# A change to a kernel

A Trainium2 kernel in Tile. Each change is traced through the code before it is run; then its result is given, and at the end why.

## The inputs

From the reference program:

~~~python
kernel_name = 'mk_xattn_seq_d2_seqx_r4_71e0de'
~~~

The reference program's inputs, by name, type and shape:

~~~text
x: float32 [1, 2048, 256]
ctx_1024: float32 [1, 1601, 256]
mask_1x1xSxS_ik0: int32 [1, 1, 2048, 2048]
L0_xattn_attn_qkv_w: float32 [256, 768]
L0_xattn_attn_qkv_b: float32 [768]
L0_xattn_attn_proj_w: float32 [256, 256]
L0_xattn_attn_proj_b: float32 [256]
L0_xattn_crs_qkv_w: float32 [256, 768]
L0_xattn_crs_qkv_b: float32 [768]
L0_xattn_crs_proj_w: float32 [256, 256]
L0_xattn_crs_proj_b: float32 [256]
L0_xattn_mlp_fc1_w: float32 [256, 1024]
L0_xattn_mlp_fc1_b: float32 [1024]
L0_xattn_mlp_fc2_w: float32 [1024, 256]
L0_xattn_mlp_fc2_b: float32 [256]
L0_xattn_ada_w: float32 [256, 2304]
L0_xattn_ada_b: float32 [2304]
L1_xattn_sa_qw: float32 [256, 256]
L1_xattn_sa_qb: float32 [256]
L1_xattn_sa_kw: float32 [256, 256]
L1_xattn_sa_kb: float32 [256]
L1_xattn_sa_vw: float32 [256, 256]
L1_xattn_sa_vb: float32 [256]
L1_xattn_sa_ow: float32 [256, 256]
L1_xattn_sa_ob: float32 [256]
L1_xattn_ca_qw: float32 [256, 256]
L1_xattn_ca_qb: float32 [256]
L1_xattn_ca_kw: float32 [256, 256]
L1_xattn_ca_kb: float32 [256]
L1_xattn_ca_vw: float32 [256, 256]
L1_xattn_ca_vb: float32 [256]
L1_xattn_ca_ow: float32 [256, 256]
L1_xattn_ca_ob: float32 [256]
L1_xattn_w1: float32 [256, 1024]
L1_xattn_b1: float32 [1024]
L1_xattn_w2: float32 [1024, 256]
L1_xattn_b2: float32 [256]
L1_xattn_g1: float32 [256]
L1_xattn_be1: float32 [256]
L1_xattn_g2: float32 [256]
L1_xattn_be2: float32 [256]
L1_xattn_g3: float32 [256]
L1_xattn_be3: float32 [256]
~~~

## The kernel

This version passes the check below. Parts that the changes do not touch are left out, as marked.

~~~python
import math
from contextlib import ExitStack
import numpy as np
import concourse.bass as bass
import concourse.tile as tile
from concourse import bacc, mybir
from concourse.bass_utils import run_bass_kernel_spmd
from concourse.masks import make_identity
from concourse._compat import with_exitstack
F32 = mybir.dt.float32
F32R = mybir.dt.float32r
BF16 = mybir.dt.bfloat16
I32 = mybir.dt.int32
AF = mybir.ActivationFunctionType
ALU = mybir.AluOpType
AX = mybir.AxisListType
PSUM = bass.MemoryType.PSUM
DRAM = bass.MemoryType.DRAM
P = 128
D = 256
H = 16
HD = 16
NG = 4
S = 2048
SC = 1601
DFF = 1024
BLK = 512
NB = S // BLK
TPB = BLK // P
SCALE = 0.25
MASKED = -float(2**60)
PH = 32
ONE = HD
VW = HD + 1
GW = 4 * VW
NP = H // 2
SLOT = S // 2
ST = SLOT // P
ORDER = ((0, 1, 2, 3), (2, 3, 0, 1), (2, 3, 0, 1), (2, 3, 0, 1))
KEYS = (((0, 1), (2, 3)), ((0, 1), (2, 3)), ((2, 3), (0, 1)), ((0, 1), (2, 3)))
CTX = ((0, 512), (512, 384), (896, 512), (1408, 193))
SPLIT = ORDER[2][0]
EB = 5
WB = 5
HB = 8
AHEAD = 4
SPACING = 0.75
COLUMNS = 6
def key_rows(st, n):
    return CTX[n][1] if st == 3 else BLK
def slot_rows(st, slot):
    return sum(key_rows(st, n) for n in KEYS[st][slot])
def slots_of(st, b):
    return ((b // 2,), (1 - b // 2,), (0, 1), (0, 1))[st]
@with_exitstack
def two_layers(ctx: ExitStack, tc: tile.TileContext, a: dict, out: bass.AP):
    nc = tc.nc
    def pool(name, bufs=1, **kw):
        return ctx.enter_context(tc.tile_pool(name=name, bufs=bufs, **kw))
# ... lines 60 to 64 left out
    sb = pool("sb")
    ps = pool("ps", space=PSUM)
    dr = pool("dr", space=DRAM)
    small = [1]
    streaming = [False]
    unfinished: list = []
    def flush(banks):
        for entry in [e for e in unfinished if e[0] in banks]:
            if entry in unfinished:
                unfinished.remove(entry)
            while entry[1]:
                entry[1].pop(0)()
    def big_ps(dtype=F32):
        flush((None,))
        return ps.tile([P, 2, BLK], dtype, tag="s", bufs=3, name="s_ps")
    def one_ps(dtype=F32, n=None):
        n = small[0] if n is None else n
        flush((n,))
        return ps.tile([P, BLK], dtype, tag=f"m{n}", bufs=1, name=f"m{n}_ps")
    BANK = "bank"
    def piece(*steps):
        yield BANK
        if streaming[0]:
            n = small[0]
            m = one_ps(n=n)
        else:
            n = None
            while len([e for e in unfinished if e[0] is None]) > 2:
                flush_one()
            m = ps.tile([P, 2, BLK], F32, tag="s", bufs=3, name="s_ps")[:, 0, :]
        left = [lambda f=f: f(m) for f in steps[1:]]
        entry = (n, left)
        unfinished.append(entry)
        steps[0](m)
        while left:
            yield 1 if len(left) > 1 else 0
            if left:
                left.pop(0)()
        if entry in unfinished:
            unfinished.remove(entry)
    def flush_one():
        entry = next(e for e in unfinished if e[0] is None)
        unfinished.remove(entry)
        while entry[1]:
            entry[1].pop(0)()
    made = sb.tile([P, P], F32, tag="half", bufs=3, name="made")
    make_identity(nc, made)
    identR = sb.tile([P, P], F32R, tag="identR", name="identR")
    nc.vector.tensor_copy(identR, made)
    ident = identR.bitcast(F32)
    ident16 = sb.tile([P, P], BF16, tag="ident16", name="ident16")
    nc.vector.tensor_copy(ident16, ident)
    minus_half = sb.tile([P, TPB], F32, tag="minus_half", name="minus_half")
    nc.gpsimd.memset(minus_half, -0.5)
    negpad = sb.tile([P, TPB, P], F32R, tag="negpad", name="negpad")
    zero = sb.tile([P, TPB, P], F32, tag="half", bufs=3, name="zero")
    nc.gpsimd.memset(zero, 0.0)
    nc.vector.tensor_copy(negpad, zero)
    sel = sb.tile([P, 2, P], F32R, tag="sel", name="sel")
    for i in range(2):
        col = sb.tile([P, 1], F32, tag=f"col{i}", name="col")
        v = ident.rearrange("p (c x) -> p c x", c=2)[:, :, 2 * i : 2 * i + 2]
        nc.vector.tensor_reduce(col, v, AX.XY, ALU.add)
        nc.vector.tensor_copy(sel[:, i, :], col.to_broadcast([P, P]))
    kT: list = [[None, None] for _ in range(NG)]
    V: list = [[None, None] for _ in range(NG)]
    for g in range(NG):
        for s in range(2):
            kT[g][s] = sb.tile([P, 2, SLOT], F32R, tag=f"kT{g}{s}", name="kT")
            V[g][s] = sb.tile([P, ST * GW + HD], F32, tag=f"V{g}{s}", name="V")
            nc.gpsimd.memset(V[g][s][:, ST * GW :], 0.0)
    def load_x(t, src):
        nc.sync.dma_start(t, src)
    def x_in(b):
        return a["x"][b * BLK : (b + 1) * BLK, :].rearrange("(t p) d -> p t d", p=P)
    def along(row, n=TPB, parts=P):
        return row.unsqueeze(1).to_broadcast([parts, n, D])
    def stage(shape, dtype=F32, name="t"):
        return sb.tile(shape, dtype, tag="stage", bufs=2, name=name)
    def half(shape, dtype=F32, name="half"):
        return sb.tile(shape, dtype, tag="half", bufs=3, name=name)
    def hidden(shape, dtype=F32, name="hid"):
        return sb.tile(shape, dtype, tag="hidden", bufs=HB, name=name)
    mod_dr = dr.tile([2, 9 * D], F32, tag="mod", name="mod_dr")
    def load_rows(first, n, gate=None):
        t = sb.tile([P, 3, D], F32, tag="rows", bufs=2, name="rows")
        nc.sync.dma_start(
            t[:, :n, :], a["rows"][:, first * D : (first + n) * D].partition_broadcast(P)
        )
        if gate is not None:
            at = (gate * 3 + 2) * D
            for h in range(2):
                nc.sync.dma_start(
                    t[:, 1 + h, :], mod_dr[h : h + 1, at : at + D].partition_broadcast(P)
                )
        return t
# ... lines 161 to 163 left out
    def load_attn(n, raw_tile, between=None):
        w = a[f"w_attn{n}"]
        t = sb.tile([P, 2, 2, 2, P], F32, tag="w_qk", name="w_qk")
        for k in range(2):
            raw = raw_tile()
            nc.sync.dma_start(raw, w[:, k * 2 * BLK : (k + 1) * 2 * BLK])
            src = raw.rearrange("p (w g c i r) -> p w c g i r", w=2, g=NG, c=2, i=2)
            for qk in range(2):
                for c in range(2):
                    nc.gpsimd.tensor_copy(
                        t[:, k, qk, c, :].rearrange("p (g i d) -> p g i d", g=NG, i=2),
                        src[:, qk, c, :, :, :HD],
                    )
        if between is not None:
            between()
        wv = sb.tile([P, 2, D], F32, tag="w_v", name="w_v")
        nc.sync.dma_start(wv, w[:, 2048:2560].rearrange("p (k c) -> p k c", k=2))
        bv = sb.tile([P, D], F32, tag="bv", name="bv")
        nc.sync.dma_start(bv, a["rows"][:, n * D : (n + 1) * D].partition_broadcast(P))
        weights[n] = t, wv, bv
    def load_output(n):
        t = outputs[n] = sb.tile([P, 2, D], F32, tag="w_p", name="w_p")
        nc.sync.dma_start(t, a[f"w_attn{n}"][:, 2560:].rearrange("p (k c) -> p k c", k=2))
    def load_mlp(i):
        t = []
        for n in range(4):
            t.append(sb.tile([P, 1024], F32, tag="w_mlp", bufs=WB, name="w_mlp"))
            nc.sync.dma_start(t[n], a[f"w_mlp{i}"][:, n * 1024 : (n + 1) * 1024])
        return t[:2], [v.rearrange("p (f c) -> p f c", c=D) for v in t[2:]]
    c2 = hidden([2, D], name="c2")
    nc.sync.dma_start(c2, a["ctx"][0:2, :])
    ada = []
    def load_ada(n0):
        n = min(BLK, 9 * D - n0)
        ada_b = hidden([2, BLK], name="ada_b")
        nc.sync.dma_start(ada_b[:, :n], a["ada_b"][:, n0 : n0 + n].partition_broadcast(2))
        w = sb.tile([P, 2, BLK], F32, tag="e", bufs=EB, name="ada_w")
        nc.sync.dma_start(w[:, :, :n], a["ada_w"][:, :, n0 : n0 + n])
        ada.append((n0, n, w, ada_b))
    load_ada(0)
    first_x = [stage([P, TPB, D], name="xn") for _ in range(2)]
    load_x(first_x[0], x_in(0))
    qkb = sb.tile([P, 4, 2, 2], F32, tag="qkb", name="qkb")
    src = a["cols"][:, :32].rearrange("(c i r) (t w g) -> g i c r t w", c=2, i=2, t=4, w=2)
    qkb_loads = []
    for g in range(NG):
        for i in range(2):
            at = (2 * g + i) * HD
            for c in range(2):
                qkb_loads.append((qkb[at : at + HD, :, :, c], src[g, i, c, :HD]))
    def second_loads():
        load_x(first_x[1], x_in(1))
        for to, x in qkb_loads:
            nc.sync.dma_start(to, x)
    load_attn(
        0, lambda: sb.tile([P, 2 * BLK], F32, tag="q", bufs=3, name="w_raw"), second_loads
    )
    for n0 in range(BLK, 9 * D, BLK):
        load_ada(n0)
    cols = sb.tile([P, 16], F32, tag="cols", name="cols")
    nc.sync.dma_start(cols, a["cols"][:, 32:])
    sc2 = hidden([2, D], name="sc2")
    nc.scalar.activation(sc2, c2, AF.Silu)
    m = one_ps()
    for k in range(2):
        nc.tensor.transpose(m[:, 2 * k : 2 * k + 2], sc2[:, k * P : (k + 1) * P], ident[:2, :2])
    cT = sb.tile([P, 2, 2], F32, tag="cT", name="cT")
    nc.vector.tensor_copy(cT.rearrange("p k t -> p (k t)"), m[:, :4])
    by_column = one_ps(n=0)
    modc = sb.tile([P, 3, 2, 2, 2], F32, tag="modc", name="modc")
    def modulation(m, n0, n, w, ada_b):
        for k in range(2):
            nc.tensor.matmul(
                m[:2, :n], lhsT=cT[:, k, :], rhs=w[:, k, :n], start=k == 0, stop=k == 1
            )
    def store_modulation(m, n0, n, w, ada_b):
        mod = hidden([2, BLK], name="mod")
        nc.vector.tensor_tensor(mod[:, :n], m[:2, :n], ada_b[:, :n], ALU.add)
        nc.sync.dma_start(mod_dr[:, n0 : n0 + n], mod[:, :n])
        mods[n0] = mod
    mods: dict = {}
    def turn_modulation(n0, n, *_):
        mod = mods[n0]
        for v in range(n // D):
            wt = n0 // D + v
            if wt % 3 < 2:
                for k in range(2):
                    i = (wt // 3 * 2 + wt % 3) * 2 + k
                    at = v * D + k * P
                    nc.tensor.transpose(
                        by_column[:, 2 * i : 2 * i + 2], mod[:, at : at + P], ident[:2, :2]
                    )
    def take_columns(w):
        v = modc[:, w, :, :, :].rearrange("p t k h -> p (t k h)")
        nc.vector.tensor_copy(v, by_column[:, 8 * w : 8 * w + 8])
        nc.vector.tensor_scalar(v[:, 4:], v[:, 4:], 1.0, None, ALU.add)
    m = one_ps()
    for f in (modulation, store_modulation):
        f(m, *ada[0])
    turn_modulation(*ada[0])
    take_columns(0)
    def other_modulations():
        for last, n in zip(ada, ada[1:]):
            def product(m, last=last, n=n):
                modulation(m, *n)
                if last[0]:
                    turn_modulation(*last)
            yield from piece(product, lambda m, n=n: store_modulation(m, *n))
        yield 0
        turn_modulation(*ada[-1])
        for w in (1, 2):
            take_columns(w)
    done: set = set()
    keys_dr: dict = {}
    values_dr: dict = {}
    queries_dr: dict = {}
    xs: dict = {}
    def normalize(dst, src, eps):
        mv = sb.tile([P, TPB, 2], F32, tag="mv", bufs=2, name="mv")
        rs = sb.tile([P, TPB], F32, tag="rs", bufs=2, name="rs")
        st = sb.tile([P, TPB, 6], F32, tag="bn", bufs=2, name="bn")
        for i in range(TPB):
            nc.vector.bn_stats(st[:, i, :], src[:, i, :])
        yield 1
        for i in range(TPB):
            nc.vector.bn_aggr(mv[:, i, :], st[:, i, :])
        ve = sb.tile([P, TPB], F32, tag="ve", bufs=2, name="ve")
        nc.vector.tensor_scalar(ve, mv[:, :, 1], eps, None, ALU.add)
        nc.gpsimd.tensor_tensor(rs, ve, minus_half, ALU.pow)
        yield 1
        for i in range(TPB):
            nc.vector.tensor_scalar(
                dst[:, i, :], src[:, i, :], mv[:, i, 0:1], rs[:, i : i + 1],
                ALU.subtract, ALU.mult,
            )
        yield 1
    def transposed(src, n=BLK, mod=None, tag="hT"):
        hT = sb.tile([P, 2, BLK], F32, tag=tag, name="hT")
        even = n + n % 2
        def turn(m, k):
            for i in range((n + P - 1) // P):
                r = min(P, n - i * P)
                nc.tensor.transpose(
                    m[:, i * P : i * P + r], src[:r, i, k * P : (k + 1) * P], ident[:r, :r]
                )
        def take(m, k):
            dst = hT[:, k, :n]
            on_act = k == 0 or streaming[0]
            if mod is not None:
                shift = modc[:, mod[0], 0, k, mod[1] : mod[1] + 1]
                scale = modc[:, mod[0], 1, k, mod[1] : mod[1] + 1]
                if on_act:
                    nc.scalar.activation(dst, m[:, :n], AF.Identity, bias=shift, scale=scale)
                else:
                    nc.vector.tensor_scalar(dst, m[:, :n], scale, shift, ALU.mult, ALU.add)
            elif on_act:
                nc.scalar.copy(dst, m[:, :n])
            else:
                nc.vector.tensor_copy(dst, m[:, :n])
            if even > n:
                nc.vector.tensor_copy(hT[:, k, n:even], hT[:, k, n - 1 : n])
        for k in range(2):
            yield from piece(lambda m, k=k: turn(m, k), lambda m, k=k: take(m, k))
        return hT
    def halves(st, w, hT, b, n):
        wqk = weights[st][0]
        if w:
            slot = 0 if b in KEYS[st][0] else 1
            at = KEYS[st][slot].index(b) * BLK
            if (st, slot) not in keys_dr:
                keys_dr[st, slot] = dr.tile([2, 2, P, SLOT], F32, tag="k", bufs=8, name="k_dr")
            d = keys_dr[st, slot][:, :, :, at : at + BLK]
        else:
            d = queries_dr[st, b] = dr.tile(
                [2, 2, P, BLK], F32, tag="q", bufs=4 * NB, name="q_dr"
            )
        def product(m, c):
            for k in range(2):
                nc.tensor.matmul(
                    m[:, :n], lhsT=wqk[:, k, w, c, :], rhs=hT[:, k, :n], start=k == 0, stop=k == 1
                )
        def split(m, c):
            hi, lo = half([P, BLK], F32R, name="hi"), half([P, BLK], F32R, name="lo")
            bias = qkb[:, st, w, c : c + 1]
            nc.scalar.activation(hi[:, :n], m[:, :n], AF.Identity, bias=bias)
            nc.vector.scalar_tensor_tensor(
                lo[:, :n], m[:, :n], bias, hi[:, :n].bitcast(F32), ALU.add, ALU.subtract
            )
            for i, t in enumerate((hi, lo)):
                nc.sync.dma_start(d[c, i, :, :n], t[:, :n].bitcast(F32))
        for c in range(2):
            yield from piece(lambda m, c=c: product(m, c), lambda m, c=c: split(m, c))
        if not w:
            done.add(("q", st, b))
    def values(st, hT, b, n):
        _, wv, bv = weights[st]
        t = stage([P, TPB, H * VW], name="v")
        by_head = t.rearrange("p t (h d) -> p t h d", h=H)
        nc.gpsimd.memset(by_head[:, :, :, HD:], 1.0)
        d = dr.tile([P, TPB, H * VW], F32, tag="v", bufs=4 * NB, name="v_dr")
        spans = [(i, min(P, n - i * P)) for i in range((n + P - 1) // P)]
        def product(m, two):
            for j, (i, r) in enumerate(two):
                for k in range(2):
                    nc.tensor.matmul(
                        m[:r, j * D : (j + 1) * D], lhsT=hT[:, k, i * P : i * P + r],
                        rhs=wv[:, k, :], start=k == 0, stop=k == 1,
                    )
        def add(m, two):
            full = [i for i, r in two if r == P]
            rest = [i for i, r in two if r < P]
            for r, ii, j in ((P, full, 0), (two[-1][1], rest, len(full))):
                if ii:
                    nc.vector.tensor_tensor(
                        by_head[:r, ii[0] : ii[0] + len(ii), :, :HD],
                        m[:r, j * D : (j + len(ii)) * D].rearrange(
                            "p (t h d) -> p t h d", t=len(ii), h=H
                        ),
                        along(bv[:r], len(ii), r).rearrange("p t (h d) -> p t h d", h=H),
                        ALU.add,
                    )
        for i in range(0, len(spans), 2):
            two = spans[i : i + 2]
            yield from piece(
                lambda m, two=two: product(m, two), lambda m, two=two: add(m, two)
            )
        full = n // P
# ... lines 391 to 394 left out
    def keys_and_values(st, hT, b, n=BLK):
        yield from halves(st, 1, hT, b, n + n % 2)
        done.add(("keys", st, b))
        yield from values(st, hT, b, n)
        done.add(("values", st, b))
    def project(st, b, finish):
        oT, wp = blocks[st, b]["oT"], outputs[st]
        def product(m, n):
            y = m.rearrange("p (t d) -> p t d", d=D)
            for q2 in range(2):
                qt = 2 * n + q2
                for k in range(2):
                    nc.tensor.matmul(
                        y[:, q2, :], lhsT=oT[:, k, qt * P : (qt + 1) * P],
                        rhs=wp[:, k, :], start=k == 0, stop=k == 1,
                    )
        for n in range(2):
            yield from piece(
                lambda m, n=n: product(m, n),
                lambda m, n=n: finish(n, m.rearrange("p (t d) -> p t d", d=D)),
            )
        done.add(("project", st, b))
    def gated(r, t, b):
        def finish(n, y):
            u = half([P, 2, D], name="u")
            nc.vector.tensor_tensor(u, y, along(r[:, 0, :], 2), ALU.add)
            nc.gpsimd.tensor_tensor(u, u, along(r[:, 1 + b // 2, :], 2), ALU.mult)
            th = t[:, 2 * n : 2 * n + 2, :]
            nc.gpsimd.tensor_tensor(th, th, u, ALU.add)
        return finish
    def biased(r, t):
        def finish(n, y):
            u = half([P, 2, D], name="u")
            nc.vector.tensor_tensor(u, y, along(r[:, 0, :], 2), ALU.add)
            th = t[:, 2 * n : 2 * n + 2, :]
            nc.gpsimd.tensor_tensor(th, th, u, ALU.add)
        return finish
    def post_norm(r, t):
        yield from normalize(t, t, 1e-5)
        for i in (1, 2):
            op = ALU.mult if i == 1 else ALU.add
            for n in range(2):
                th = t[:, 2 * n : 2 * n + 2, :]
                nc.gpsimd.tensor_tensor(th, th, along(r[:, i, :], 2), op)
        yield 4
    def mlp(w, ci, func, hT, finish, between=None):
        w1, w2 = w
        hid: list = [None] * (DFF // P)
        squares: list = [None] * (DFF // P)
        gelu = func != AF.Relu
        b = 0.044715
        a_ = math.sqrt(2.0 / math.pi)
        def up(m, f):
            for k in range(2):
                nc.tensor.matmul(
                    m, lhsT=w1[k][:, f * P : (f + 1) * P], rhs=hT[:, k, :],
                    start=k == 0, stop=k == 1,
                )
        def take(m, f):
            hid[f] = hidden([P, BLK])
            bias = cols[:, ci + f : ci + f + 1]
            if not gelu:
                nc.scalar.activation(hid[f], m, func, bias=bias)
                return
# ... lines 459 to 466 left out
        def add_cube(f):
            if f >= 0:
                nc.vector.scalar_tensor_tensor(
                    squares[f], squares[f], 0.25 / b, hid[f], ALU.add, ALU.mult
                )
        def take_tanh(f):
            if f >= 0:
                nc.scalar.activation(squares[f], squares[f], AF.Tanh, scale=8.0 * a_ * b)
        def finish_gelu(f):
            if f >= 0:
                nc.vector.scalar_tensor_tensor(
                    hid[f], squares[f], 1.0, hid[f], ALU.add, ALU.mult
                )
        n_f = DFF // P
        for f in range(n_f):
            yield from piece(lambda m, f=f: up(m, f), lambda m, f=f: take(m, f))
        if gelu:
            yield 0
# ... lines 485 to 489 left out
            finish_gelu(n_f - 1)
        if between is not None:
            between()
        def down(m, n, q2):
            qt = 2 * n + q2
            for f in range(DFF // P):
                nc.tensor.matmul(
                    m[:, q2 * D : (q2 + 1) * D], lhsT=hid[f][:, qt * P : (qt + 1) * P],
                    rhs=w2[f // 4][:, f % 4, :], start=f == 0, stop=f == DFF // P - 1,
                )
        for n in range(2):
            yield from piece(
                *(lambda m, n=n, q2=q2: down(m, n, q2) for q2 in range(2)),
                lambda m, n=n: finish(n, m.rearrange("p (t d) -> p t d", d=D)),
            )
    def residual(src):
        t = sb.tile([P, TPB, D], F32, tag="t", name="t")
        load_x(t, src)
        return t
    def kept(key, t):
        xs[key] = dr.tile([P, TPB, D], F32, tag="xs", bufs=2 * NB, name="x_dr")
        nc.sync.dma_start(xs[key], t)
    def attn_raw():
        return stage([P, 2 * BLK], name="w_raw")
    def first_keys(b, tag):
        t = first_x[b]
        yield from normalize(t, t, 1e-6)
        first_hT[b] = yield from transposed(t, mod=(0, b // 2), tag=tag)
        yield from halves(0, 1, first_hT[b], b, BLK)
        done.add(("keys", 0, b))
    def first_values(b):
        yield from values(0, first_hT[b], b, BLK)
        done.add(("values", 0, b))
    first_hT: dict = {}
    def chain_first(b):
        t = stage([P, TPB, D], name="xn")
        load_x(t, x_in(b))
        yield 3
        yield from normalize(t, t, 1e-6)
        hT = yield from transposed(t, mod=(0, b // 2))
        yield from halves(0, 0, hT, b, BLK)
        yield from keys_and_values(0, hT, b)
        if b == NB - 1:
            load_attn(1, attn_raw)
    def chain_self(b):
        t = residual(x_in(b))
        yield from project(0, b, gated(rows["a0"], t, b))
        if b == ORDER[0][-1]:
            load_output(1)
            rows["m0"] = load_rows(6, 1, gate=2)
        yield 3
        yield from normalize(t, t, 1e-6)
        hT = yield from transposed(t, mod=(1, b // 2))
        yield from halves(1, 0, hT, b, BLK)
        yield from keys_and_values(1, hT, b)
        if b == ORDER[0][-1]:
            load_attn(2, attn_raw)
    def chain_cross(b):
        last = b == ORDER[1][-1]
        t = residual(x_in(b))
        yield from project(1, b, gated(rows["a1"], t, b))
        if last:
            load_output(2)
            rows["a2"] = load_rows(7, 3)
        yield 2
        xn = stage([P, TPB, D], name="xn")
        yield from normalize(xn, t, 1e-6)
        hT = yield from transposed(xn, mod=(2, b // 2))
        yield from mlp(
            mlp0[0], 0, AF.Gelu_apprx_tanh, hT, gated(rows["m0"], t, b),
            (lambda: mask_part(1)) if last else None,
        )
        if last:
            rows["a3"] = load_rows(10, 3)
        kept((2, b), t)
# ... lines 565 to 567 left out
        yield from halves(2, 0, hT, b, BLK)
        if last:
            background.extend([chain_context(n), 0, False] for n in range(NB))
    def chain_masked(b):
        last = b == ORDER[2][-1]
        t = residual(xs[2, b])
        yield from project(2, b, biased(rows["a2"], t))
        yield 3
        yield from post_norm(rows["a2"], t)
        if last:
            load_output(3)
            mlp1.append(load_mlp(1))
            rows["m1"] = load_rows(13, 3)
        kept((3, b), t)
# ... lines 582 to 585 left out
    def chain_context(n):
        if n == 0:
            yield 20
            load_attn(3, attn_raw)
        r0, r = CTX[n]
        c = stage([P, TPB, D], name="c")
# ... lines 592 to 600 left out
    def chain_last(b):
        t = residual(xs[3, b])
        yield from project(3, b, biased(rows["a3"], t))
        yield 3
        yield from post_norm(rows["a3"], t)
        hT = yield from transposed(t)
        yield from mlp(mlp1[0], 8, AF.Relu, hT, biased(rows["m1"], t))
        yield 3
        yield from post_norm(rows["m1"], t)
        nc.sync.dma_start(out[b * BLK : (b + 1) * BLK, :].rearrange("(t p) d -> p t d", p=P), t)
# ... lines 611 to 614 left out
    def advance(entry):
        try:
            got = next(entry[0])
        except StopIteration:
            return False
        entry[2] = got is BANK
        if got is not BANK:
            entry[1] = now[0] + got
        return True
    def alone(gens):
        entries = [[g, 0, False] for g in gens]
        while entries:
            entries = [e for e in entries if advance(e)]
    def ensure(what):
        while what not in done:
            if not advance(background[0]):
                background.pop(0)
# ... lines 632 to 635 left out
    def want(*place):
        waiting.extend((kind, *place) for kind in ("keys", "values"))
    def turn_of(entry):
        kind, st, g, slot = entry[0]
        return (st, *((g, slot) if st == 3 else (slot, g)), kind)
    def load_slot(kind, st, g, slot):
# ... lines 642 to 646 left out
        def keys(c, i):
            at = 64 * c + HD * i
            nc.sync.dma_start(
                kT[g][slot][at : at + HD, :, :even].bitcast(F32),
                d[c, i % 2, 2 * g * HD : (2 * g + 2) * HD, :even].rearrange(
                    "(q d) t -> d q t", d=HD
                ),
            )
        def values(j, n):
            r = key_rows(st, n)
            dst = V[g][slot][:, j * TPB * GW : (j + 1) * TPB * GW].rearrange(
                "p (t c) -> p t c", c=GW
            )
            src = values_dr[st, n][:, :, g * GW : (g + 1) * GW]
            full = r // P
            nc.sync.dma_start(dst[:, :full, :], src[:, :full, :])
            if r % P:
                nc.sync.dma_start(dst[: r % P, full, :], src[: r % P, full, :])
        what = (kind, st, g, slot)
        loaded.add(what)
        if kind == "keys":
            if st == 2 and slot == 1 and g in (1, 2):
                kT[g][slot] = sb.tile([P, 2, SLOT], F32R, tag=f"kT{g}{slot}", name="kT")
# ... lines 670 to 677 left out
    def load_needed(kind, u):
        need = [(kind, u["st"], u["g"], slot) for slot in u["slots"]]
        load_ready(need)
        assert all(w in loaded for w in need)
    def load_ready(need=()):
        for w in list(waiting):
            if w in need or all((w[0], w[1], n) in done for n in KEYS[w[1]][w[3]]):
                waiting.remove(w)
                load_slot(*w)
        if need:
            for entry in [e for e in transfers if e[0] in need]:
                transfers.remove(entry)
                entry[1]()
        elif transfers:
            transfers.pop(0)[1]()
    def load_queries(u):
        st, b, g = u["st"], u["b"], u["g"]
        ensure(("q", st, b))
        u["q"] = sb.tile([P, 2, BLK], F32R, tag="q", bufs=3, name="q")
        d = queries_dr[st, b]
        for c in range(2):
            for i in range(4):
                at = 64 * c + HD * i
                nc.sync.dma_start(
                    u["q"][at : at + HD].bitcast(F32),
                    d[c, i // 2, 2 * g * HD : (2 * g + 2) * HD, :].rearrange(
                        "(q d) t -> d q t", d=HD
                    ),
                )
    bias_rows: dict = {}
    bias_columns: dict = {}
    def mask_rows(b, slot, qt, j):
        if (b, slot, qt) not in bias_rows:
            if b != SPLIT:
                t = sb.tile([P, 2, SLOT], BF16, tag="w_mlp", bufs=WB, name="bias")
                for s in range(2):
                    bias_rows[b, s, qt] = t[:, s, :]
            elif slot == 0:
                t = sb.tile([P, TPB, SLOT], BF16, tag="kT11", name="bias")
                for q in range(TPB):
                    bias_rows[b, slot, q] = t[:, q, :]
            else:
                t = sb.tile([P, 2, SLOT], BF16, tag="w_mlp", bufs=WB, name="bias")
                for q2 in range(2):
                    bias_rows[b, slot, qt + q2] = t[:, q2, :]
        raw = sb.tile([P, BLK], I32, tag="raw", bufs=2, name="raw")
# ... lines 724 to 729 left out
    def mask_part(slot):
        for n in range(2 * TPB):
            later.append([n, lambda n=n: mask_rows(SPLIT, slot, n // 2, n % 2), False])
    def mask_columns(b, slot, kt):
        if (b, slot, kt) not in bias_columns:
            if b == SPLIT and slot == 0:
                t = sb.tile([P, ST, BLK], BF16, tag="kT21", name="biasT")
# ... lines 737 to 750 left out
    def maxima(u):
# ... lines 752 to 754 left out
        for slot in u["slots"]:
# ... lines 756 to 761 left out
        def pair(qt, n, i):
            if "pm" not in u:
                load_needed("keys", u)
                u["pm"] = sb.tile([P, TPB, 2, 2, len(chunks)], F32, tag="pm", bufs=2, name="pm")
# ... lines 766 to 793 left out
    def negated(u):
        neg = sb.tile([P, TPB, 2, 2], F32, tag="neg", bufs=2, name="neg")
        nc.vector.tensor_reduce(
            neg.rearrange("p t c i -> p (t c i)"),
            u["pm"].rearrange("p t c i n -> p (t c i) n"), AX.X, ALU.max, negate=True,
        )
        v = negpad.rearrange("p t (c x) -> p t c x", c=2)
        nc.vector.tensor_copy(v[:, :, :, 0:3:2], neg)
        nc.vector.tensor_tensor(
            v[:, :, :, 1:4:2], neg, v[:, :, :, 0:3:2].bitcast(F32), ALU.subtract
        )
    def as_rows(u):
# ... lines 806 to 811 left out
        u["nm"] = sb.tile([P, BLK], F32R, tag="nm", bufs=2, name="nm")
        nc.scalar.copy(u["nm"], m)
        if "part" in u:
            t = sb.tile([P, 2, 4 * BLK // P], F32, tag="mh", bufs=2, name="mh")
# ... lines 816 to 821 left out
            def add():
                n = u["minus"] = part_tile(u, "minus")
                nc.vector.tensor_tensor(n, t[:, 0, :], t[:, 1, :], ALU.add)
            later.append([4, add, False])
    def part_tile(u, name):
        return sb.tile([P, 4 * BLK // P], F32, tag=f"{name}{u['g']}{u['part']}", name=name)
    def weights_of(u):
        st, b, g = u["st"], u["b"], u["g"]
        masked = st == 2
        u["tiles"] = [
            (slot, kt, min(P, slot_rows(st, slot) - kt * P))
            for slot in u["slots"] for kt in range(-(-slot_rows(st, slot) // P))
        ]
        u["e"] = {}
        def pair(n, i):
            slot, kt, r = u["tiles"][n]
# ... lines 838 to 858 left out
            e = u["e"][n, i] = sb.tile([P, 2, BLK], F32, tag="e", bufs=EB, name="e")
            nc.scalar.activation(e[:r], s[:r], AF.Exp, scale=SCALE)
        return [lambda n=n, i=i: pair(n, i) for n in range(len(u["tiles"])) for i in range(2)]
    def values_of(u):
        g = u["g"]
        tiles = u["tiles"]
        load_needed("values", u)
        def add(n, cut):
            slot, kt, r = tiles[n]
            if n == 0:
                u["av"] = one_ps(n=u["i"] % 2)
            for j in range(4):
                nc.tensor.matmul(
                    u["av"][PH * j : PH * (j + 1), cut],
                    lhsT=V[g][slot][:r, kt * GW + j * VW : kt * GW + j * VW + PH],
                    rhs=u["e"][n, j % 2][:r, j // 2, cut],
                    start=n == 0,
                    stop=n == len(tiles) - 1,
                )
        steps: list = []
        for n in range(len(tiles)):
            if n in (0, len(tiles) - 1):
                steps += [lambda n=n: add(n, slice(0, BLK)), None]
            else:
                for hf in range(2):
                    cut = slice(hf * (BLK // 2), (hf + 1) * (BLK // 2))
                    steps.append(lambda n=n, cut=cut: add(n, cut))
        return steps
    def copy_sums(u):
        st, b, g = u["st"], u["b"], u["g"]
        first_part = u.get("part") == 0
        if g == 0 and not first_part:
            before = ORDER[st].index(b)
            if before:
                ensure(("project", st, ORDER[st][before - 1]))
            elif st:
                ensure(("project", st - 1, ORDER[st - 1][-1]))
            blocks[st, b]["oT"] = sb.tile([P, 2, BLK], F32, tag="oT", name="oT")
        sums = half([P, BLK], name="sums")
        nc.scalar.copy(sums, u["av"])
        if "part" in u:
            u["weights"] = part_tile(u, "weights")
        else:
            u["weights"] = sb.tile([P, 4 * BLK // P], F32, tag="rd", bufs=4, name="weights")
        for j in range(4):
            nc.sync.dma_start(
                u["weights"][PH * j : PH * (j + 1), :], sums[PH * j + ONE : PH * j + ONE + 1, :]
            )
        at = (g % 2) * (P // 2)
        if first_part:
            dst = first_sums[g] = dr.tile([P // 2, BLK], F32, tag="o", bufs=NG, name="o_dr")
        else:
            dst = blocks[st, b]["oT"][at : at + P // 2, g // 2, :]
        for j in range(4):
            nc.sync.dma_start(dst[HD * j : HD * (j + 1), :], sums[PH * j : PH * j + HD, :])
        if st < 3 and b in (ORDER[st][-1], ORDER[st][1]):
            for slot in u["slots"]:
# ... lines 916 to 923 left out
    def invert(u):
        rd = sb.tile([P, 4 * BLK // P], F32, tag="rd", bufs=4, name="rd")
        nc.vector.reciprocal(rd, u["weights"])
        u["rd"] = to_rows(u, rd, sb.tile([P, BLK], F32, tag="rd_rows", name="rd_rows"))
    def to_rows(u, rd, dst):
        d = dr.tile([4, BLK], F32, tag="rd", bufs=4, name="rd_dr")
        nc.sync.dma_start(d.rearrange("j (p c) -> (j p) c", p=PH), rd)
        at = (u["g"] % 2) * (P // 2)
        nc.sync.dma_start(dst[at : at + P // 2, :], d.unsqueeze(1).to_broadcast([4, HD, BLK]))
        return dst[at : at + P // 2, :]
    def divide(u):
        g = u["g"]
        at = (g % 2) * (P // 2)
        v = blocks[u["st"], u["b"]]["oT"][at : at + P // 2, g // 2, :]
        nc.gpsimd.tensor_tensor(v, v, u["rd"], ALU.mult)
        if u.get("part") == 1:
            rows_, sums = u["rd_first"], u["first"]
            nc.gpsimd.tensor_tensor(sums, sums, rows_, ALU.mult)
            nc.gpsimd.tensor_tensor(v, v, sums, ALU.add)
    def compare(u, w):
        n = 4 * BLK // P
        f = u["factors"] = sb.tile([P, 2, n], F32, tag="factors", bufs=2, name="factors")
        both = sb.tile([P, n], F32, tag="rd", bufs=4, name="both")
        nc.vector.tensor_tensor(both, w["minus"], u["minus"], ALU.min)
        for i, x in enumerate((w, u)):
            nc.vector.tensor_tensor(f[:, i, :], both, x["minus"], ALU.subtract)
        nc.scalar.activation(f, f, AF.Exp, scale=SCALE)
    def invert_both(u, w):
        n = 4 * BLK // P
        f = u["factors"]
        p = sb.tile([P, 2, n], F32, tag="factors", bufs=2, name="products")
        for i, x in enumerate((w, u)):
            nc.vector.tensor_tensor(p[:, i, :], f[:, i, :], x["weights"], ALU.mult)
        nc.vector.tensor_tensor(p[:, 0, :], p[:, 0, :], p[:, 1, :], ALU.add)
        nc.vector.reciprocal(p[:, 1, :], p[:, 0, :])
        for i in range(2):
            nc.vector.tensor_tensor(f[:, i, :], f[:, i, :], p[:, 1, :], ALU.mult)
        u["rd"] = to_rows(u, f[:, 1, :], sb.tile([P, BLK], F32, tag="rd_rows", name="rd_rows"))
    def fetch_first(u):
        at = (u["g"] % 2) * (P // 2)
        u["rd_first"] = to_rows(u, u["factors"][:, 0, :], half([P, BLK], name="rd_first"))
        t = half([P, BLK], name="first")
        nc.sync.dma_start(t[at : at + P // 2, :], first_sums[u["g"]])
        u["first"] = t[at : at + P // 2, :]
    def chain_after(u):
        go = now[0] + (9 if "part" in u else 8)
        def gen():
            yield max(0, go - now[0])
            yield from chains[u["st"]](u["b"])
        background.append([gen(), 0, False])
    def stream(stages):
        units = []
        for st in stages:
            for b in ORDER[st]:
                blocks[st, b] = {}
                if (st, b) == (2, SPLIT):
                    units += [
                        {"st": st, "b": b, "g": g, "slots": (slot,), "part": slot}
                        for slot in range(2) for g in range(NG)
                    ]
                else:
                    units += [
                        {"st": st, "b": b, "g": g, "slots": slots_of(st, b)} for g in range(NG)
                    ]
        for i, u in enumerate(units):
            u["i"] = i
        columns: list = []
        at = 0
        for u in units:
            steps = [(slot, kt) for slot in u["slots"] for kt in range(-(-slot_rows(u["st"], slot) // P))]
            if u["st"] == 2 and u["g"] == 0:
                columns += [
                    (at + 2 * n - COLUMNS, u["b"], slot, kt) for n, (slot, kt) in enumerate(steps)
                ]
            u["start"], u["steps"] = at, 2 * len(steps)
            at += 2 * len(steps)
        todo: list = []
        for u, w in zip(reversed(units), [*reversed(units[:-1]), None]):
            tiles = maxima(u)
            n = len(tiles)
            begin, length = (w["start"], w["steps"]) if w else (-n, n)
            for k in range(n - 1, -1, -1):
                due = begin + k * length / n - AHEAD
                if u.get("part") == 1 and u["g"] == 0:
                    due = begin + (n - 1) * length / n - AHEAD - (n - 1 - k) * SPACING
                todo.append([min(due, todo[-1][0] - SPACING) if todo else due, u, tiles[k]])
        def take_maxima(step):
            while todo and todo[-1][0] <= step:
                _, u, f = todo.pop()
                f()
                if not todo or todo[-1][1] is not u:
                    all_maxima(u)
        def all_maxima(u):
            negated(u)
            later.append([3, lambda: as_rows(u), True])
            if u.get("part") == 0 and u["g"] == NG - 1:
                want(2, 1, 1)
        def evict():
            if unfinished and background and not background[0][2] and background[0][1] <= now[0]:
                if not advance(background[0]):
                    background.pop(0)
        def after(step):
            now[0] += 1
            due = [x for x in later if x[0] <= 0]
            later[:] = [[x[0] - 1, *x[1:]] for x in later if x[0] > 0]
            for x in due:
                x[1]()
            turned = any(x[2] for x in due)
            while columns and columns[0][0] <= step:
                mask_columns(*columns.pop(0)[1:])
                turned = True
            load_ready()
            soon = any(x[0] <= 0 and x[2] for x in later)
            soon = soon or (columns and columns[0][0] <= step + 1)
            if background and background[0][1] <= now[0]:
                if not background[0][2] or not (turned or soon):
                    if not advance(background[0]):
                        background.pop(0)
        streaming[0] = True
        for u in units[:2]:
            load_queries(u)
        for step in range(math.floor(todo[-1][0]), 0):
            small[0] = 1
            evict()
            take_maxima(step)
            after(step)
        pending: list = []
        step = 0
        for u in units:
            i = u["i"]
            masked = u["st"] == 2
            small[0] = i % 2
            second = weights_of(u)
            for s2 in range(len(second)):
                if masked:
                    evict()
                if s2 == 3:
                    pending += values_of(u)
                if s2 == 1 and i + 2 < len(units):
                    load_queries(units[i + 2])
                take_maxima(step)
                f = pending.pop(0) if pending else None
                if masked:
                    second[s2]()
                after(step)
                if f:
                    f()
                if not masked:
                    evict()
                    second[s2]()
# ... lines 1074 to 1076 left out
                if s2 == 2 and i:
                    w = units[i - 1]
                    copy_sums(w)
                    part = w.get("part")
                    if part is None:
                        later.append([3, lambda w=w: invert(w), False])
                        later.append([6, lambda w=w: divide(w), False])
                    elif part == 1:
                        v = units[i - 1 - NG]
                        later.append([3, lambda w=w, v=v: compare(w, v), False])
                        later.append([4, lambda w=w, v=v: invert_both(w, v), False])
                        later.append([7, lambda w=w: (fetch_first(w), divide(w)), False])
                    if w["g"] == NG - 1 and part != 0:
                        chain_after(w)
        small[0] = len(units) % 2
        for f in pending:
            if f:
                f()
        for x in later:
            x[1]()
        flush((0, 1))
        streaming[0] = False
        w = units[-1]
        copy_sums(w)
        invert(w)
        divide(w)
        chain_after(w)
        while background:
            if not advance(background[0]):
                background.pop(0)
        flush((None,))
    alone([first_keys(0, "hT"), first_keys(1, "oT")])
    flush((None,))
    for slot in range(2):
        for g in range(NG):
            want(0, g, slot)
    load_ready([("keys", 0, 0, 0)])
    alone([halves(0, 0, first_hT[b], b, BLK) for b in range(2)])
    flush((None,))
    flush((0, 1))
    def load_gates():
        rows["a0"] = load_rows(4, 1, gate=0)
        rows["a1"] = load_rows(5, 1, gate=1)
    later += [
        [40, lambda: nc.vector.tensor_scalar(cols[:, :8], cols[:, :8], 0.5, None, ALU.mult), False],
        [50, lambda: load_output(0), False],
        [60, load_gates, False],
        [120, lambda: mlp0.append(load_mlp(0)), False],
    ]
    background += [[other_modulations(), 0, False]]
    background += [[first_values(b), 0, False] for b in range(2)]
    background += [[chain_first(b), 0, False] for b in (2, 3)]
    stream(range(4))
def _padded(w):
    w = np.asarray(w)
    t = np.zeros((*w.shape[:-1], NG, 4, PH), w.dtype)
    t[..., :HD] = w.reshape(*w.shape[:-1], NG, 4, HD)
    return t.reshape(*w.shape[:-1], NG, P)
def _by_partition(w):
    w = np.asarray(w)
    w = w.reshape(w.shape[0] // P, P, -1)
    return np.ascontiguousarray(w.transpose(1, 0, 2)).reshape(P, -1)
def _attn_weights(q, k, v, p):
    qk = np.stack([_padded(q), _padded(k)], axis=1)
    return np.concatenate([_by_partition(qk), _by_partition(v), _by_partition(p)], axis=1)
def _attn_cols(q, k):
    k = _padded(k).reshape(NG, 4, PH)
    k[:, :, ONE] = 1.0
    return np.concatenate([_padded(q).T, k.reshape(NG, P).T], axis=1)
def kernel(**inputs):
    i = {k: np.asarray(v) for k, v in inputs.items()}
    attn = []
    for name in ("attn", "crs"):
        w, b = i[f"L0_xattn_{name}_qkv_w"], i[f"L0_xattn_{name}_qkv_b"]
        attn.append(
            {
                **{c: (w[:, n * D : (n + 1) * D], b[n * D : (n + 1) * D]) for n, c in enumerate("qkv")},
# ... lines 1154 to 1156 left out
    for name in ("sa", "ca"):
        attn.append({c: (i[f"L1_xattn_{name}_{c}w"], i[f"L1_xattn_{name}_{c}b"]) for c in "qkvo"})
    cols = [_attn_cols(t["q"][1], t["k"][1]) for t in attn]
    cols += [i["L0_xattn_mlp_fc1_b"].reshape(-1, P).T, i["L1_xattn_b1"].reshape(-1, P).T]
    rows = [
        *(t["v"][1] for t in attn),
# ... lines 1163 to 1167 left out
    arrays = {
        "x": i["x"].reshape(S, D),
        "ctx": i["ctx_1024"].reshape(SC, D),
        "mask": i["mask_1x1xSxS_ik0"].reshape(S, S),
        "ada_w": _by_partition(i["L0_xattn_ada_w"]).reshape(P, 2, 9 * D),
        "ada_b": i["L0_xattn_ada_b"].reshape(1, -1),
        "cols": np.concatenate(cols, axis=1),
        "rows": np.concatenate(rows).reshape(1, -1),
        "w_mlp0": np.concatenate(
# ... lines 1177 to 1180 left out
    for n, t in enumerate(attn):
        arrays[f"w_attn{n}"] = _attn_weights(*(t[c][0] for c in "qkvo"))
    nc = bacc.Bacc("TRN2", target_bir_lowering=False, num_devices=1)
    fed, args = {}, {}
    for name, v in arrays.items():
        v = np.ascontiguousarray(v)
        fed[f"in_{name}"] = v
        args[name] = nc.dram_tensor(
            f"in_{name}", v.shape, mybir.dt.from_np(v.dtype), kind="ExternalInput"
        ).ap()
    out = nc.dram_tensor("out", (S, D), F32, kind="ExternalOutput").ap()
# ... lines 1192 to 1196 left out
~~~

## The check

Each version is built for the chip and then run in the instruction-level simulator with its race detector on. The run must end, and the outputs must be finite and agree with the reference within bounds. A version can fail by a data race, a semaphore race, a deadlock, NaN or inf, wrong values, a read of memory that it has not written, or a refusal by the build. The simulator fills memory that was never written with NaN and refuses most reads of bytes that still belong to an earlier tile. Tile gives a tile its slot at its first write; tiles of one tag take their slots in the order in which the code first writes them, while other ready work may be reordered; a deadlock over slots is found when the kernel is built.

## Change 1, to the kernel above

~~~diff
--- before.py
+++ after.py
@@ -197,7 +197,7 @@
         n = min(BLK, 9 * D - n0)
         ada_b = hidden([2, BLK], name="ada_b")
         nc.sync.dma_start(ada_b[:, :n], a["ada_b"][:, n0 : n0 + n].partition_broadcast(2))
-        w = sb.tile([P, 2, BLK], F32, tag="e", bufs=EB, name="ada_w")
+        w = sb.tile([P, 2, BLK], F32, tag="w_mlp", bufs=WB, name="ada_w")
         nc.sync.dma_start(w[:, :, :n], a["ada_w"][:, :, n0 : n0 + n])
         ada.append((n0, n, w, ada_b))
     load_ada(0)
@@ -205,25 +205,22 @@
     load_x(first_x[0], x_in(0))
     qkb = sb.tile([P, 4, 2, 2], F32, tag="qkb", name="qkb")
     src = a["cols"][:, :32].rearrange("(c i r) (t w g) -> g i c r t w", c=2, i=2, t=4, w=2)
-    qkb_loads = []
+    load_attn(
+        0, lambda: sb.tile([P, 2 * BLK], F32, tag="q", bufs=3, name="w_raw"),
+        lambda: load_x(first_x[1], x_in(1)),
+    )
+    cols = sb.tile([P, 16], F32, tag="cols", name="cols")
+    def other_loads():
+        for n0 in range(BLK, 9 * D, BLK):
+            load_ada(n0)
+        nc.sync.dma_start(cols, a["cols"][:, 32:])
+    sc2 = hidden([2, D], name="sc2")
+    nc.scalar.activation(sc2, c2, AF.Silu)
     for g in range(NG):
         for i in range(2):
             at = (2 * g + i) * HD
             for c in range(2):
-                qkb_loads.append((qkb[at : at + HD, :, :, c], src[g, i, c, :HD]))
-    def second_loads():
-        load_x(first_x[1], x_in(1))
-        for to, x in qkb_loads:
-            nc.sync.dma_start(to, x)
-    load_attn(
-        0, lambda: sb.tile([P, 2 * BLK], F32, tag="q", bufs=3, name="w_raw"), second_loads
-    )
-    for n0 in range(BLK, 9 * D, BLK):
-        load_ada(n0)
-    cols = sb.tile([P, 16], F32, tag="cols", name="cols")
-    nc.sync.dma_start(cols, a["cols"][:, 32:])
-    sc2 = hidden([2, D], name="sc2")
-    nc.scalar.activation(sc2, c2, AF.Silu)
+                nc.scalar.dma_start(qkb[at : at + HD, :, :, c], src[g, i, c, :HD])
     m = one_ps()
     for k in range(2):
         nc.tensor.transpose(m[:, 2 * k : 2 * k + 2], sc2[:, k * P : (k + 1) * P], ident[:2, :2])
@@ -257,11 +254,12 @@
         v = modc[:, w, :, :, :].rearrange("p t k h -> p (t k h)")
         nc.vector.tensor_copy(v, by_column[:, 8 * w : 8 * w + 8])
         nc.vector.tensor_scalar(v[:, 4:], v[:, 4:], 1.0, None, ALU.add)
-    m = one_ps()
-    for f in (modulation, store_modulation):
-        f(m, *ada[0])
-    turn_modulation(*ada[0])
-    take_columns(0)
+    def first_modulation():
+        m = one_ps()
+        for f in (modulation, store_modulation):
+            f(m, *ada[0])
+        turn_modulation(*ada[0])
+        take_columns(0)
     def other_modulations():
         for last, n in zip(ada, ada[1:]):
             def product(m, last=last, n=n):
@@ -273,6 +271,7 @@
         turn_modulation(*ada[-1])
         for w in (1, 2):
             take_columns(w)
+        done.add("modulations")
     done: set = set()
     keys_dr: dict = {}
     values_dr: dict = {}
@@ -343,12 +342,22 @@
                     m[:, :n], lhsT=wqk[:, k, w, c, :], rhs=hT[:, k, :n], start=k == 0, stop=k == 1
                 )
         def split(m, c):
-            hi, lo = half([P, BLK], F32R, name="hi"), half([P, BLK], F32R, name="lo")
+            if streaming[0]:
+                both = None
+                hi, lo = half([P, BLK], F32R, name="hi"), half([P, BLK], F32R, name="lo")
+            else:
+                both = sb.tile([P, 2, BLK], F32R, tag="w_mlp", bufs=WB, name="hi_lo")
+                hi, lo = both[:, 0, :], both[:, 1, :]
             bias = qkb[:, st, w, c : c + 1]
             nc.scalar.activation(hi[:, :n], m[:, :n], AF.Identity, bias=bias)
             nc.vector.scalar_tensor_tensor(
                 lo[:, :n], m[:, :n], bias, hi[:, :n].bitcast(F32), ALU.add, ALU.subtract
             )
+            if both is not None:
+                nc.sync.dma_start(
+                    d[c, :, :, :n].rearrange("i p n -> p i n"), both[:, :, :n].bitcast(F32)
+                )
+                return
             for i, t in enumerate((hi, lo)):
                 nc.sync.dma_start(d[c, i, :, :n], t[:, :n].bitcast(F32))
         for c in range(2):
@@ -513,7 +522,8 @@
         return stage([P, 2 * BLK], name="w_raw")
     def first_keys(b, tag):
         t = first_x[b]
-        yield from normalize(t, t, 1e-6)
+        if b:
+            yield from normalize(t, t, 1e-6)
         first_hT[b] = yield from transposed(t, mod=(0, b // 2), tag=tag)
         yield from halves(0, 1, first_hT[b], b, BLK)
         done.add(("keys", 0, b))
@@ -971,7 +981,7 @@
             yield max(0, go - now[0])
             yield from chains[u["st"]](u["b"])
         background.append([gen(), 0, False])
-    def stream(stages):
+    def stream(stages, start_up):
         units = []
         for st in stages:
             for b in ORDER[st]:
@@ -1039,9 +1049,10 @@
                 if not background[0][2] or not (turned or soon):
                     if not advance(background[0]):
                         background.pop(0)
+        load_queries(units[0])
+        start_up()
         streaming[0] = True
-        for u in units[:2]:
-            load_queries(u)
+        later.append([1, lambda: load_queries(units[1]), False])
         for step in range(math.floor(todo[-1][0]), 0):
             small[0] = 1
             evict()
@@ -1105,6 +1116,9 @@
             if not advance(background[0]):
                 background.pop(0)
         flush((None,))
+    for _ in normalize(first_x[0], first_x[0], 1e-6):
+        pass
+    first_modulation()
     alone([first_keys(0, "hT"), first_keys(1, "oT")])
     flush((None,))
     for slot in range(2):
@@ -1113,20 +1127,24 @@
     load_ready([("keys", 0, 0, 0)])
     alone([halves(0, 0, first_hT[b], b, BLK) for b in range(2)])
     flush((None,))
-    flush((0, 1))
+    def start_up():
+        other_loads()
+        alone([first_values(b) for b in range(2)])
+        flush((None,))
+        flush((0, 1))
+        background.extend([chain_first(b), 0, False] for b in (2, 3))
+        background.append([other_modulations(), 0, False])
     def load_gates():
+        ensure("modulations")
         rows["a0"] = load_rows(4, 1, gate=0)
         rows["a1"] = load_rows(5, 1, gate=1)
     later += [
         [40, lambda: nc.vector.tensor_scalar(cols[:, :8], cols[:, :8], 0.5, None, ALU.mult), False],
         [50, lambda: load_output(0), False],
-        [60, load_gates, False],
+        [70, load_gates, False],
         [120, lambda: mlp0.append(load_mlp(0)), False],
     ]
-    background += [[other_modulations(), 0, False]]
-    background += [[first_values(b), 0, False] for b in range(2)]
-    background += [[chain_first(b), 0, False] for b in (2, 3)]
-    stream(range(4))
+    stream(range(4), start_up)
 def _padded(w):
     w = np.asarray(w)
     t = np.zeros((*w.shape[:-1], NG, 4, PH), w.dtype)
~~~

### Trace

1. The diff, hunk by hunk.
- `load_ada`: `w` moves from tag `e` (5 slots) to tag `w_mlp` (5 slots).
- Loads: `load_attn(0)` comes earlier; ada chunks 1..4 and the `cols` DMA go into `other_loads`; `sc2` precedes `ada_b` 1..4 in tag `hidden`; `qkb` is loaded from `nc.scalar`.
- The first modulation becomes `first_modulation()` (tag `m1`, and `by_column` in tag `m0`). `other_modulations` adds a done mark.
- `split`: outside streaming, one `hi_lo` tile in `w_mlp` and one DMA to `d[c]`.
- `first_keys` skips the normalize for b=0, which a loop at the end now runs.
- `stream`: `start_up`, `load_queries` of unit 0 before it, and unit 1's through `later`.
- Background order: `chain_first(2)`, `chain_first(3)`, then `other_modulations`; `first_values` are run alone. `load_gates` moves to 70 with an `ensure`.

2. Slot sizes in `w_mlp`. `[P,2,BLK]` F32 is 4096 bytes, as are `[P,1024]` F32 and `[P,2,SLOT]` BF16. The tag does not grow. First writes run ada 0, eight `hi_lo` (two per `halves`, four calls), then ada 1..4. Each `hi_lo` ends with its DMA and ada 0 with its product, so ada 1..4 find slots. `load_mlp(0)` at 120 comes after `load_gates` at 70, whose `ensure` drains the ada readers. No trouble from this tag.

3. Does `hidden` (8 slots) close on itself? Order: c2, ada_b0, sc2, mod0, ada_b1..4 makes eight. mod1..mod4 then reuse c2, ada_b0, sc2, mod0. All four are dead by then: mod0 is turned in `first_modulation`, and `if last[0]` keeps it from being turned again. Closed.

4. New operands. `both[:, 0, :]` and `both[:, 1, :]` are F32R slices written by ScalarE and VectorE. The DMA source is `p i n` with partitions in dim 0, and `d[c]` rearranged to `p i n` matches it in shape. Both halves are full because n=512. `nc.scalar` is an HWDGE issuer, which the Trainium skill's DMA page allows for plain copies. `qkb` is first read in `split`, after its loads in program order.

5. Names and order. `first_x[0]` is normalized before `first_keys(0)`, and `take_columns(0)` writes `modc[:,0]` before `transposed(mod=(0,0))` reads it. `cols` is loaded in `start_up`, before the `later` entry at 40. `load_queries(units[0])` needs `("q",0,0)`, which `halves(0,0)` marked done. `first_hT[0]` in tag `hT` is read by `first_values` before `chain_first(2)` takes that tag. `load_queries(units[1])` fires within the first two steps, long before its maxima near step -4. All in order.

6. PSUM: who holds `m0`? `by_column = one_ps(n=0)` is the single-slot tag `m0` (`bufs=1`). It is first written by `turn_modulation(*ada[0])` in `first_modulation`. Its last accesses are `take_columns(w)` for w in 1, 2, at the end of `other_modulations`. The slot is not released before those. The next `m0` tile must therefore not be something that those accesses need.

7. When is the next `m0` tile written? Before streaming, pieces use tag `s`. In the pre-stream loop `small[0] = 1`, so pieces use `m1`. At step 0, unit 0 sets `small[0] = 0`: a piece product there takes `m0`. At `s2 == 3`, `values_of` of unit 0 queues `u["av"] = one_ps(n=u["i"] % 2)`, which is `m0` again. So `other_modulations` has to be finished by about step 3.

8. How long is the pre-stream part? Unit 0 has `slots_of(0,0) = (0,)`, i.e. 1024 keys. `maxima` is partly left out; `pair(qt, n, i)` and the `pm` shape suggest 4 x 2 x 2 = 16 entries with 512-key chunks. `begin = -16`, so the first due is -16 - 4 = -20: about 20 steps.

9. How far does the background get in 20 steps? An entry advances at most once in `after` and once in `evict`, the latter only with something unfinished and not at BANK. A piece runs: BANK, product (yield 0), then the next `evict` does the take and reaches the next BANK, and `after` issues the next product. That is one piece per step at best. `chain_first(2)`: `yield 3`, three `yield 1` in `normalize`, then 2 pieces in `transposed`, 2 in query halves, 2 in key halves and 2 in values, about 14 steps. `chain_first(3)` costs the same. The two take about 28 steps before `other_modulations` sees its first `advance`, because only `background[0]` advances. It then needs four more pieces. It starts near step +8 and ends past +12, later if `turned` holds steps back.

10. Before the change `other_modulations` stood first in `background`: four pieces, done in about six of the 20 steps, all in `m1`. The change takes that away.

11. Is there a cycle, or does reordering of ready work save it? At step 3 to 4 unit 0's `av` is the `m0` tile behind `by_column`. It waits for the last `take_columns`, which needs mod3 and hence the modulation products. Those are traced after `av`, and their banks are `m0` or `m1` by `small[0]`; lines 1074 to 1076 are left out and may switch it.
- A product in `m0` stands behind unit 0's `av` (or a step 0 to 2 chain piece) in the one-slot tag. That tile waits for `by_column`, which waits for the product: a closed cycle.
- A product in `m1` stands behind earlier `m1` tiles. If all four fell there inside unit 0, they might be scheduled early. However, `chain_first(3)` pieces at steps 0 to 2 are traced with `small[0] = 0`, in `m0`. Those pieces produce its hT, keys or values, and the later `m1` pieces of that chain depend on them through `hT` or stand behind them. The products come after those `m1` pieces in the same tag.
- If they fall in unit 1, `av` of unit 1 also needs `e` tiles. The five `e` slots are freed only by unit 0's adds into the blocked `av`.
The middle case leans on unseen lines, but the other routes close.

12. Could the `ensure` at 70 help? It only traces instructions later still; program order against `m0` is unchanged. `copy_sums` of unit 0 at step 18 reads the same stuck `av`.

13. Weighing. Tags `w_mlp`, `hidden` and `q`, the operands, and the first writes all hold. The one fault found is the moved `other_modulations`: `by_column` keeps the only `m0` slot while unit 0's sums and the chain pieces ask for it, and its remaining writers sit behind them. A slot cycle found at build is expected; nothing else is met sooner.

Verdict before the run: it deadlocks (chance of passing: 12 in 100).

### Result

The version deadlocked.

~~~text
DeadlockException: Deadlock detected!
Tile m0_ps_633 (needed by I-634, InstMatmult from kernel.py::305) is waiting for a slot of tag 'm0' of pool 'ps' (bufs=1); all of that tag's slots are held by m0_ps_164.
If the tiles on a line above must be live at the same time, raise bufs= for their tag or give some of them another tag.
  line 1210, in kernel: with tile.TileContext(nc) as tc:
~~~

## Trying a fix

Steps 9 and 13 found it. `m0_ps_164` is `by_column`; `m0_ps_633` is a chain piece's bank, and line 305, counted from the hunk headers, is the `transpose` in `turn`, likely for `chain_first(3)`. `start_up` appends `other_modulations`, which frees `m0`, behind both chains.

~~~diff
--- before.py
+++ after.py
@@ -1133,6 +1133,6 @@
         flush((None,))
         flush((0, 1))
+        background.append([other_modulations(), 0, False])
         background.extend([chain_first(b), 0, False] for b in (2, 3))
-        background.append([other_modulations(), 0, False])
     def load_gates():
         ensure("modulations")
~~~

Four pieces take about six of the roughly 20 steps before step 0, all in `m1`, so `take_columns(2)` precedes the next `m0` tile. `chain_first(3)` then ends near step 20, well before block 2 needs slot 1's keys. No tile is added. The remaining risk is a fault that the build stop hid, in the early loads, `hi_lo` or `start_up`; the printed lines show none. Chance of passing: 87 in 100.

The patched version passed the check.

The pass confirms that tracing `other_modulations` ahead of both chains frees `m0` in time; it was not run on a chip. The patch cures the fault for the check. It gives up the change's order of chains before modulations. `by_column` still holds `m0` across pieces, so the cure rests on a lead whose length, roughly 20 steps, depends on left-out lines of `maxima`. Taking a tile for each turn and copying its columns out before the next piece would remove the long hold. The printed tags leave no bank over for a separate tag: `s` takes six of the eight, and `m0` and `m1` one each.

## Why change 1 failed

The rule is in the text of the check and in the message: tiles of one tag are first written in code order, and a one-slot tag waits for its holder's last use. In the passing kernel `other_modulations` came first in `background`, so the last reads of `by_column` were traced before step 0, when `small[0]` becomes 0 and pieces begin to ask for its tag.

On a chip. The build stops while the instructions are being ordered, so no program exists and nothing reaches a chip.

The trace in hindsight. The prediction of a deadlock was right, and by the real cause. Steps 6 and 9 decided it: the long-lived holder, and about 14 steps per chain in a 20-step lead. Recounted, `chain_first(2)` issues its last product at about step -6 and ends at about -5, and `chain_first(3)` reaches its first transposes at about step 2, with `small[0] = 0`, which fits the instruction named.

Step 7 is false in "has to be finished by about step 3". By its own earlier sentence, a piece product takes `m0` while `small[0]` is 0, here at steps 0 to 2, one of `other_modulations` included, so its products had to be traced before step 0. The message likewise names a background piece as the waiting tile, and not unit 0's `av`.

Step 8 rested on the left-out body of `maxima`; step 11 on left-out lines of `stream` and a guess about early scheduling. The failing run settles that a cycle exists, but not which bank each modulation product would get. The patched version's pass fits the lead of step 8, in which the modulations finish before step 0 once they come first.

To carry over. When background work is reordered, find every tile that stays live across it. Where its tag can run out of slots, check that nothing its last use needs stands behind the next tile that asks for that tag. Tracing the last use before that tile is the simple way to be sure.
